# A change to a kernel

A Trainium2 kernel in raw Bass. Each change is traced through the code before it is run; then its result is given, and at the end why.

## The inputs

From the reference program:

~~~python
kernel_name = 'mk_cond_seq_d4_seqx_r4_77bd22'
~~~

The reference program's inputs, by name, type and shape:

~~~text
x: float32 [32, 256, 288]
cond_1152: float32 [32, 288]
L0_cond_w_mod: float32 [288, 1728]
L0_cond_b_mod: float32 [1728]
L0_cond_w_qkv: float32 [288, 864]
L0_cond_b_qkv: float32 [864]
L0_cond_g_q: float32 [18]
L0_cond_g_k: float32 [18]
L0_cond_w_proj: float32 [288, 288]
L0_cond_b_proj: float32 [288]
L0_cond_w1: float32 [288, 1152]
L0_cond_b1: float32 [1152]
L0_cond_w2: float32 [1152, 288]
L0_cond_b2: float32 [288]
L1_cond_qkv_w: float32 [288, 864]
L1_cond_qkv_b: float32 [864]
L1_cond_out_w: float32 [288, 288]
L1_cond_out_b: float32 [288]
L1_cond_w1: float32 [288, 1152]
L1_cond_b1: float32 [1152]
L1_cond_w2: float32 [1152, 288]
L1_cond_b2: float32 [288]
L1_cond_ada_w: float32 [288, 1728]
L1_cond_ada_b: float32 [1728]
L2_cond_w_qkv: float32 [288, 864]
L2_cond_b_qkv: float32 [864]
L2_cond_w_proj: float32 [288, 288]
L2_cond_b_proj: float32 [288]
L2_cond_qn_g: float32 [18]
L2_cond_qn_b: float32 [18]
L2_cond_kn_g: float32 [18]
L2_cond_kn_b: float32 [18]
L2_cond_w1: float32 [288, 1152]
L2_cond_b1: float32 [1152]
L2_cond_w2: float32 [1152, 288]
L2_cond_b2: float32 [288]
L2_cond_w_ada: float32 [288, 1728]
L2_cond_b_ada: float32 [1728]
L3_cond_P: float32 [288, 64]
L3_cond_W: float32 [2016, 288]
L3_cond_b: float32 [2016]
~~~

## The kernel

This version passes the check below. Parts that the changes do not touch are left out, as marked.

~~~python
from contextlib import ExitStack
import numpy as np
import concourse.bass as bass
from concourse import mybir
F32 = mybir.dt.float32
F32R = mybir.dt.float32r
I32 = mybir.dt.int32
ALU = mybir.AluOpType
ACT = mybir.ActivationFunctionType
AX = mybir.AxisListType
B, T, D = 32, 256, 288
H, HD = 16, 18
F = 4 * D
LAYERS = 3
P = 128
NT = T // P
# ... lines 17 to 25 left out
ROT = 64
# ... lines 27 to 40 left out
def build(nc, t):
    with ExitStack() as ctx:
        def sb(name, shape, dt=F32, at=ctx):
            return at.enter_context(nc.sbuf_tensor(name, shape, dt))
        def ps(name, shape):
            return ctx.enter_context(nc.psum_tensor(name, shape, F32))
        def sem(name):
            return ctx.enter_context(nc.semaphore(name))
        s = {name: sem(name) for name in PER_RUN}
        def wait(eng, name, run, k):
            value = upto(name, run, k)
            if not (isinstance(value, int) and value <= 0):
                eng.wait_ge(s[name], value)
        S = ps("S", [P, 4, 512])
        ABANK = [ps("A0", [P, 512]), ps("A1", [P, 512])]
        MBANK = [ps("M0", [P, 512]), ps("M1", [P, 512])]
        ident = sb("ident", [P, P])
# ... lines 58 to 60 left out
        mhalf = sb("mhalf", [P, 2])
# ... lines 62 to 65 left out
        preamble(nc, t, sem, S, ABANK, MBANK, ident, modT, U, UT, mhalf, low_rows, gates, expm)
# ... lines 67 to 136 left out
        w_in = sem("w_in")
        w_hi = sem("w_hi")
        w_lo = sem("w_lo")
        v_in = [sem("v_in0"), sem("v_in1")]
        v_hi = sem("v_hi")
        v_lo = sem("v_lo")
        p_in = sem("p_in")
        w_mean = sem("w_mean")
        w_step = sem("w_step")
        set_done = sem("set_done")
        dve_step = sem("dve_step")
# ... lines 148 to 175 left out
        def high_a(act, layer):
            act.wait_ge(w_in, 16 * NCH * (layer + 1))
            for c, (_, to) in enumerate(a_chunks(layer)):
                if c < KC and QK_EPS[layer] is not None:
                    act.wait_ge(w_mean, (layer // 2) * KC + c + 1)
                act.activation(to[0], arrive[c], ACT.Identity).then_inc(w_hi, 1)
        def high_m(act, layer, cs):
            for c in cs:
                _, rows, cols, to = m_chunks(layer)[c]
                act.wait_ge(v_in[c % V_RING], 16 * (layer * NCH // V_RING + c // V_RING + 1))
                act.activation(to[0], vst[c % V_RING][0:rows, 0:cols], ACT.Identity).then_inc(v_hi, 1)
        def low_mix(dve, to, stage):
            return dve.scalar_tensor_tensor(out=to, in0=to.bitcast(F32), scalar=low_rows[0:MIX, :], in1=stage, op0=ALU.mult, op1=ALU.add)
# ... lines 189 to 206 left out
        def center(dve, columns, rows):
            by_head = columns.rearrange("p (h d) -> p h d", d=HD)
            mean = sm[0:rows, 0:2 * H]
            weight_step(dve, dve.tensor_reduce(mean, by_head, AX.X, ALU.add))
            weight_step(dve, dve.tensor_scalar(mean, mean, -1.0 / HD, None, ALU.mult))
            weight_step(dve, dve.tensor_tensor(by_head, by_head, mean.unsqueeze(2).broadcast_to([rows, 2 * H, HD]), ALU.add))
# ... lines 213 to 228 left out
        for layer in range(LAYERS):
# ... lines 230 to 262 left out
            with ExitStack() as lc:
# ... lines 264 to 315 left out
                def _(pool):
                    def constants():
# ... lines 318 to 329 left out
                        pool.tensor_scalar(pick[:, :, :], pickf[:, :, :], 1.0, 0.0, ALU.mult, ALU.add).then_inc(set_done, 1)
                        pool.wait_ge(set_done, 14)
                    def A_mod(n, layer, first):
                        wait(pool, "a_xf", n, 0)
                        pool.tensor_copy(amod[:, :], modT[:, layer, 0:6, bass.ds(n - first, 1)].rearrange("p c b -> p (c b)")).then_inc(s["a_mod"], 1)
                    def M_mod(n):
                        wait(pool, "m_xf", n, 0)
                        pool.tensor_copy(mmod[:, :], modT[:, layer, 6:12, bass.ds(n - first, 1)].rearrange("p c b -> p (c b)")).then_inc(s["m_mod"], 1)
                    def A_rstd(n):
# ... lines 339 to 341 left out
                        pool.tensor_scalar(veA[:, :], mvA[:, :, 1], 1.0, 1e-6, ALU.mult, ALU.add).then_inc(s["a_ve"], 1)
                        wait(pool, "a_ve", n, 1)
                        pool.tensor_tensor(rsA[:, :], veA[:, :], mhalf[:, :], ALU.pow).then_inc(s["a_rs"], 1)
                    def M_rstd(n):
# ... lines 346 to 348 left out
                        pool.tensor_scalar(veM[:, :], mvM[:, :, 1], 1.0, 1e-6, ALU.mult, ALU.add).then_inc(s["m_ve"], 1)
                        wait(pool, "m_ve", n, 1)
                        pool.tensor_tensor(rsM[:, :], veM[:, :], mhalf[:, :], ALU.pow).then_inc(s["m_rs"], 1)
# ... lines 352 to 355 left out
                    def A_xh(n):
# ... lines 357 to 359 left out
                        pool.tensor_scalar(xh[:, :, :], xf[:, 0:FULL, :], 1.0, 0.0, ALU.mult, ALU.add).then_inc(s["a_xh"], 1)
                        wait(pool, "a_xf", n, 3)
                        constant_wait(pool)
                        pool.tensor_scalar(xm[0:KP, :], xf[0:KP, FULL, :], 1.0, 0.0, ALU.mult, ALU.add).then_inc(s["a_xh"], 1)
                    def M_xh(n):
                        wait(pool, "m_h", n, 0)
                        for c in range(KC):
# ... lines 367 to 369 left out
                            pool.tensor_scalar(to, of, 1.0, 0.0, ALU.mult, ALU.add).then_inc(s["m_xh"], 1)
# ... lines 371 to 376 left out
                    def M_residual(n):
# ... lines 378 to 382 left out
                        pool.tensor_tensor(xb[:, :, :], x1[:, :, :], gbM[:, :].unsqueeze(1).broadcast_to([P, NT, D]), ALU.add).then_inc(s["m_xb"], 1)
                    def M_hh(n, f):
# ... lines 385 to 388 left out
                        pool.tensor_scalar(hh[:, 2 * f:2 * f + m, :].rearrange("p m c -> p (m c)"), hf[:, f % 2, 0:m * T],
                                           1.0, 0.0, ALU.mult, ALU.add).then_inc(s["m_hh"], 1)
# ... lines 391 to 423 left out
                def _(act):
# ... lines 425 to 427 left out
                    def M_xf(n):
# ... lines 429 to 432 left out
                        for c in range(KC):
# ... lines 434 to 436 left out
                            act.activation(xf2[0:r, c, :], MBANK[c // 2][0:r, (c % 2) * T:(c % 2 + 1) * T], ACT.Identity,
                                           bias=mmod[0:r, c:c + 1], scale=mmod[0:r, 3 + c:4 + c]).then_inc(s["m_xf"], 1)
                    def A_xf(n, c):
# ... lines 440 to 445 left out
                        act.activation(xf[0:r, c, :], MBANK[1][0:r, (c % 2) * T:(c % 2 + 1) * T], ACT.Identity,
                                       bias=amod[0:r, c:c + 1], scale=amod[0:r, 3 + c:4 + c]).then_inc(s["a_xf"], 1)
                    def M_gelu(n, f):
# ... lines 449 to 454 left out
                        act.activation(hf[:, f % 2, 0:c], MBANK[f % 2][:, 0:c], ACT.Gelu if rot else ACT.Gelu_apprx_tanh).then_inc(s["m_hf"], 1)
                    def A_qkv(n, f):
# ... lines 457 to 465 left out
                        of = ABANK[f % 2][:, 0:D]
# ... lines 467 to 473 left out
                        act.activation(to, of, ACT.Identity).then_inc(s["a_qkvd"], 1)
                    def A_square(n):
# ... lines 476 to 478 left out
                        act.activation(sq, qk[:, :, :].rearrange("p t c -> p (t c)"), ACT.Square).then_inc(s["a_sq"], 1)
                    def A_hi(n, f):
                        wait(act, "a_T", n, 2 * f + 1)
                        act.activation(qT[:, 0, 2 * f:2 * f + 2, :].rearrange("p m c -> p (m c)"), S[:, 2 * f, :], ACT.Identity).then_inc(s["a_qhi"], 1)
                        wait(act, "a_T", n, 2 * f + 2)
                        act.activation(kT[:, 0, 2 * f:2 * f + 2, :].rearrange("p m c -> p (m c)"), S[:, 2 * f + 1, :], ACT.Identity).then_inc(s["a_khi"], 1)
                    def A_shift(n):
                        wait(act, "a_nmT", n, 1)
                        act.activation(nmT[:, :], S[:, 3, 0:T], ACT.Identity).then_inc(s["a_nmc"], 1)
                    def load_table(n, i, function):
                        wait(act, "a_warm", n, i)
                        act.activation(warm[:, i:i + 1], mhalf[:, 0:1], function).then_inc(s["a_warm"], 1)
                    def A_exp(n, p, g, h):
# ... lines 492 to 496 left out
                        act.activation(pT[:, g % 2, 2 * h:2 * h + 2, :], S[:, 2 * h:2 * h + 2, :], ACT.Exp, scale=float(HD) ** -0.5).then_inc(s["a_ex"], 1)
                    def A_ohi(n):
                        wait(act, "a_nT", n, 1)
                        act.activation(oh.rearrange("p m c -> p (m c)"), ABANK[0][:, :], ACT.Identity).then_inc(s["a_oh"], 1)
                        wait(act, "a_nT", n, 2)
                        act.activation(om[0:KP, :], ABANK[1][0:KP, 0:T], ACT.Identity).then_inc(s["a_oh"], 1)
                    def R_x(n):
                        b = n - first
                        wait(act, "r_T", b, 1)
                        act.activation(xf2[0:KP, 0:2, :].rearrange("p m c -> p (m c)"), MBANK[1][0:KP, :], ACT.Identity).then_inc(s["r_x"], 1)
                        wait(act, "r_T", b, 2)
                        act.activation(xf2[0:KP, 2, :], MBANK[0][0:KP, 0:T], ACT.Identity).then_inc(s["r_x"], 1)
                    def R_z(n):
                        wait(act, "r_z", n - first, 1)
                        act.activation(zT[:, :], MBANK[1][0:ROT, 0:T], ACT.Identity).then_inc(s["r_zs"], 1)
                    def R_y(n):
                        wait(act, "r_y", n - first, 1)
                        act.activation(yT[:, :], MBANK[0][0:ROT, 0:T], ACT.Identity).then_inc(s["r_ys"], 1)
# ... lines 515 to 582 left out
                def _(dve):
# ... lines 584 to 589 left out
                    def own(op):
                        op.then_inc(dve_step, 1)
                        state["k"] += 1
                        dve.wait_ge(dve_step, state["from"] + state["k"])
# ... lines 594 to 598 left out
                    def A_stats(n):
# ... lines 600 to 603 left out
                        own(op)
# ... lines 605 to 645 left out
                    def A_heads_sum(n):
                        wait(dve, "a_sq", qk_run(n), 1)
                        op = dve.tensor_reduce(nv[:, :], sq.rearrange("p (g d) -> p g d", d=HD), AX.X, ALU.add)
                        op.then_inc(s["a_hs"], 1)
                        wait(dve, "a_hs", qk_run(n), 1)
                    def A_heads_rstd(n):
                        own(dve.tensor_scalar(nv[:, :], nv[:, :], 1.0 / HD, eps, ALU.mult, ALU.add))
                        own(dve.tensor_scalar(ny[:, :].bitcast(I32), nv[:, :].bitcast(I32), 1, None, ALU.logical_shift_right))
                        own(dve.tensor_scalar(ny[:, :].bitcast(I32), ny[:, :].bitcast(I32), -1.0, float(NEWTON_MAGIC), ALU.mult, ALU.add))
                        for _ in range(3):
                            own(dve.scalar_tensor_tensor(out=na[:, :], in0=ny[:, :], scalar=-0.5, in1=ny[:, :], op0=ALU.mult, op1=ALU.mult))
                            own(dve.tensor_tensor(na[:, :], na[:, :], nv[:, :], ALU.mult))
                            own(dve.scalar_tensor_tensor(out=ny[:, :], in0=na[:, :], scalar=1.5, in1=ny[:, :], op0=ALU.add, op1=ALU.mult))
                    def A_heads_norm(n, m):
                        wait(dve, "a_T", n, 0)
                        by_head = qk.rearrange("p t (x h d) -> p t x h d", x=2, d=HD)
                        scale = ny[:, :].rearrange("p (t x h) -> p t x h", t=NT, x=2)
                        for x in range(2):
                            for j in range(NT):
                                to = ks[:, j, :, 0:HD] if x and not rot else by_head[:, j, x]
                                op = dve.tensor_tensor(to, by_head[:, j, x], scale[:, j, x].unsqueeze(2).broadcast_to([P, H, HD]), ALU.mult)
                        own(op)
                        if m is not None:
                            M_hl(m, 1)
                        if rot:
# ... lines 671 to 674 left out
                            own(step)
                            if m is not None:
                                M_hl(m, 2)
                        for x, slots_of in ((0, qs), (1, ks))[0:2 if rot else 1]:
                            for j in range(NT):
                                step = dve.tensor_tensor(slots_of[:, j, :, 0:HD], by_head[:, j, x],
                                                         (bet if rot else gam)[:, x * HD:(x + 1) * HD].unsqueeze(1).broadcast_to([P, H, HD]),
                                                         ALU.add if rot else ALU.mult)
# ... lines 683 to 707 left out
                    def A_oraw(n, i):
                        wait(dve, "a_oT", n, 0)
                        wait(dve, "a_pv", n, 2 * i + 2)
                        dve.tensor_copy(oraw[:, 2 * i:2 * i + 2, :].rearrange("p m c -> p (m c)"), ABANK[i][:, :]).then_inc(s["a_o"], 1)
                    def A_out(n):
                        for i in range(NT):
                            wait(dve, "a_oT", n, i + 1)
                            op = dve.reciprocal(rden[:, i, :], ABANK[i][:, :].rearrange("p (h d) -> p h d", h=H)[:, :, 0])
                        own(op)
                        for i in range(NT):
                            v = ABANK[i][:, :].rearrange("p (h d) -> p h d", h=H)
# ... lines 719 to 724 left out
                    def A_olo(n):
                        wait(dve, "a_oh", n, 1)
                        dve.tensor_tensor(ol.rearrange("p m c -> p (m c)"), ABANK[0][:, :],
                                          oh.rearrange("p m c -> p (m c)").bitcast(F32), ALU.subtract).then_inc(s["a_ol"], 1)
                        wait(dve, "a_oh", n, 2)
                        dve.tensor_tensor(om[REST:2 * REST, :], ABANK[1][REST:2 * REST, 0:T], om[REST:2 * REST, :].bitcast(F32),
                                          ALU.subtract).then_inc(s["a_ol"], 1)
                    def A_x1(n):
# ... lines 733 to 737 left out
                        for i in range(NT):
                            wait(dve, "a_pr", n, i + 1)
                            dve.tensor_tensor(x1[:, i, :], ABANK[i][:, 0:D], gA[:, :], ALU.mult).then_inc(s["a_prd"], 1)
                            wait(dve, "a_prd", n, i + 1)
                            dve.tensor_tensor(x1[:, i, :], x1[:, i, :], xa[:, i, :], ALU.add).then_inc(s["a_x1"], 1)
# ... lines 743 to 745 left out
                    def M_x2(n, i):
# ... lines 747 to 750 left out
                        own(dve.tensor_tensor(xo[:, i, :], MBANK[1 - i][:, 0:D], gM[:, :], ALU.mult))
                        dve.tensor_tensor(xo[:, i, :], xo[:, i, :], xb[:, i, :], ALU.add).then_inc(s["m_x2"], 1)
                    def R_x3(n):
                        wait(dve, "m_x2", n, 2)
                        wait(dve, "r_T", n - first, 2)
                        for i in range(NT):
                            wait(dve, "r_o", n - first, i + 1)
                            dve.tensor_tensor(xo[:, i, :], MBANK[1 - i][:, 0:D], xo[:, i, :], ALU.add).then_inc(s["r_x3"], 1)
# ... lines 759 to 846 left out
                def _(pe):
# ... lines 848 to 857 left out
                    def turn_chunk(x, bank, i, c):
                        of = x[:, i, c * P:min((c + 1) * P, WIDE)]
                        return pe.transpose(bank[0:KP if c == FULL else P, (c % 2) * T + i * P:(c % 2) * T + (i + 1) * P], of, ident[:, :])
# ... lines 861 to 866 left out
                    def A_turn(n, d, part):
# ... lines 868 to 874 left out
                        for c in ((0, 1), (2,))[part]:
                            for i in range(NT):
                                op = turn_chunk(xn, MBANK[1], i, c)
                        op.then_inc(s["a_xT"], 1)
                    def A_qkv(n, f):
# ... lines 880 to 886 left out
                        tokens(ABANK[f % 2][:, 0:D], (xh, xl, xm), wqkv, i, slice(part * D, (part + 1) * D)).then_inc(s["a_qkv"], 1)
                    def A_turn_quads(bank, x, f):
                        for q in range(2):
                            for i in range(NT):
                                op = pe.transpose(bank[:, q * T + i * P:q * T + (i + 1) * P],
                                                  x[:, i, 8 * f + 4 * q:8 * f + 4 * q + 4, :].rearrange("p h d -> p (h d)"), ident[:, :])
# ... lines 893 to 912 left out
                    def A_turn_max(n):
                        wait(pe, "a_nm", n, 1)
                        for t in range(NT):
                            op = pe.transpose(S[:, 3, t * P:(t + 1) * P], nm4[:, t, :, :].rearrange("p r h -> p (r h)"), ident[:, :])
# ... lines 917 to 933 left out
                    def A_pv(n, p, g):
# ... lines 935 to 940 left out
                        for i in range(NT):
                            for a in range(4):
                                op = pe.matmul(ABANK[g // 2][32 * a:32 * a + 32, (g % 2) * T:(g % 2 + 1) * T], V[:, i, 4 * g + a, :],
# ... lines 944 to 946 left out
                    def A_turn_o(n):
                        for i in range(NT):
                            if i == 0:
                                wait(pe, "a_o", n, 2)
                            for j in range(4):
                                op = pe.transpose(ABANK[i][:, j * P:(j + 1) * P], oraw[:, j, i * P:(i + 1) * P], ident[:, :])
                            op.then_inc(s["a_oT"], 1)
                    def A_turn_n(n):
                        wait(pe, "a_on", n, 4)
                        turn3(on, ABANK, "a_nT", n)
                    def A_proj(n):
                        wait(pe, "a_ol", n, 2)
                        for i in range(NT):
                            tokens(ABANK[i][:, 0:D], (oh, ol, om), wo, i, slice(0, D)).then_inc(s["a_pr"], 1)
                    def M_turn(n, nxt):
# ... lines 962 to 967 left out
                        turn3(xn2, MBANK, "m_xT", n)
                    def M_up_part(n, m, terms):
                        f, i = divmod(m, 2)
                        every = products((xh2, xl2, xm2), w1)
                        for j in terms:
# ... lines 973 to 977 left out
                            op = pe.matmul(MBANK[f % 2][:, i * T:(i + 1) * T], by[:, m * P:(m + 1) * P], of,
# ... lines 979 to 996 left out
                    def M_down(n, i, lo, hi):
# ... lines 998 to 1001 left out
                        for z in range(lo, hi):
# ... lines 1003 to 1008 left out
                            op = pe.matmul(MBANK[1 - i][:, 0:D], x[:, k, i * P:(i + 1) * P], wt[:, k, :],
# ... lines 1010 to 1012 left out
                    def R_turn(n, p=None):
# ... lines 1014 to 1016 left out
                        for c in range(KC):
                            for i in range(NT):
                                op = pe.transpose(MBANK[1 - c // 2][0:KP, (c % 2) * T + i * P:(c % 2) * T + (i + 1) * P],
                                                  xo[:, i, c * KP:(c + 1) * KP], ident[:, :])
                            if c:
                                op.then_inc(s["r_T"], 1)
                    def R_z(n):
                        wait(pe, "r_x", n - first, 2)
                        for k in range(KC):
                            op = pe.matmul(MBANK[1][0:ROT, 0:T], U[:, k, :], xf2[0:KP, k, :], start=(k == 0), stop=(k == KC - 1))
                        op.then_inc(s["r_z"], 1)
                    def R_y(n):
# ... lines 1029 to 1031 left out
                        pe.matmul(MBANK[0][0:ROT, 0:T], eb[:, :], zT[:, :], start=True, stop=True).then_inc(s["r_y"], 1)
                    def R_out(n):
                        wait(pe, "r_ys", n - first, 1)
                        for i in range(NT):
                            pe.matmul(MBANK[1 - i][:, 0:D], yT[:, i * P:(i + 1) * P], UT[:, :], start=True, stop=True).then_inc(s["r_o"], 1)
# ... lines 1037 to 1074 left out
                            A_turn(nxt, d, 1)
                        if a is not None:
                            if not rot:
                                down1(22, 27)
                            A_scoresT(a, 3)
                        if rot and d is not None:
                            R_turn(d, nxt)
                        if a is not None:
                            A_pv(a, p, 2)
                        if rot and d is not None:
                            R_z(d)
                        if m is not None and not rot:
                            M_turn(m, nxt)
                        if a is not None:
                            A_pv(a, p, 3)
                        if rot and d is not None:
                            R_y(d)
                        if p is not None:
                            if a is None and layer == 0:
                                pe.wait_ge(set_done, 14)
                            A_turn_qk(p)
                        if rot and d is not None:
                            R_out(d)
                        if a is not None:
                            A_turn_o(a)
                        if m is not None and rot:
                            M_turn(m, nxt)
                        if not rot:
                            first_up()
                        if a is not None:
                            A_turn_n(a)
                        score(0)
                        score(1)
                        if rot:
                            first_up()
                        up(2)
                        score(2)
                        if a is not None:
                            A_proj(a)
                        score(3)
                        up(3)
                        score(4)
                        up(4)
                        score(5)
                        if nxt is not None and p is None:
                            pe.wait_ge(w_lo, NCH * (layer + 1))
                        qkv(0)
                        qkv(1)
                        down0(0, 8)
                        score(6)
                        qkv(2)
                        score(7)
                        qkv(3)
                        down0(8, 16)
                        qkv(4)
                        if p is not None:
                            A_turn_max(p)
                        down0(16, 27)
                        qkv(5)
                    slots(pe, slot)
def preamble(nc, t, sem, S, ABANK, MBANK, ident, modT, U, UT, mhalf, low_rows, gates, expm):
    HB = B // 2
    with ExitStack() as ctx:
        def sb(name, shape, dt=F32):
            return ctx.enter_context(nc.sbuf_tensor(name, shape, dt))
        cT = sb("cT", [KP, KC, B])
        sT = sb("sT", [KP, KC, B])
        wmod = sb("wmod", [KP, 2, KC, 6 * D])
        bmodT = sb("bmodT", [P, LAYERS, 12])
        bgate = sb("bgate", [B, LAYERS, 2 * D])
        grow = sb("grow", [B, 2 * D])
        WJ = 16
        wr = sb("wr", [KP, KC, 2, WJ, ROT])
        bfull = sb("bfull", [P, ROT])
        sign = sb("sign", [P, ROT])
        Bm = sb("Bm", [P, HB, ROT])
        Nm = sb("Nm", [P, HB, ROT])
        Em = sb("Em", [P, HB, ROT])
        Fm = sb("Fm", [P, HB, ROT])
        Bk = sb("Bk", [P, HB, ROT])
# ... lines 1155 to 1166 stand in the diff
        dot = sb("dot", [P, 1])
# ... lines 1168 to 1173 stand in the diff
        wr_in = [sem("wr_in0"), sem("wr_in1")]
        silu = sem("silu")
        const = sem("const")
        mod_mm = sem("mod_mm")
        mod_out = sem("mod_out")
        gate_out = sem("gate_out")
        a_mm = sem("a_mm")
        a_done = sem("a_done")
        e_mm = sem("e_mm")
# ... lines 1183 to 1189 stand in the diff
        g_step = sem("g_step")
# ... lines 1191 to 1197 stand in the diff
        SQUARE_FROM = TAYLOR_FROM + sum(Q_TAYLOR)
# ... lines 1199 to 1205 stand in the diff
        @block.sync
        def _(sp):
            for to, ap in ((cT[:, :, :], t["cT"]), (bmodT[:, :, :], t["bmodT"]), (bfull[0:ROT, :], t["bfull"]),
                           (bfull[ROT:P, :], t["bfull"]), (G[0:ROT, :], t["PT"]), (G[ROT:P, :], t["PT"])):
                sp.dma_start(to, ap).then_inc(load, 16)
            for i in range(LAYERS):
                sp.dma_start(bgate[:, i, :], t["bgate"][i].partition_broadcast(B)).then_inc(load, 16)
            for i in range(LAYERS):
                if i >= 2:
                    sp.wait_ge(mod_mm, 2 * (i - 1))
                sp.dma_start(wmod[:, i % 2, :, :], t[i]["wmod"].rearrange("(k p) n -> p k n", p=KP)).then_inc(wm_in[i % 2], 16)
            for c in range(NJ):
                if c >= 2:
                    sp.wait_ge(a_mm, c - 1)
                sp.dma_start(wr[:, :, c % 2, :, :], t["wrot"].rearrange("(k p) j i -> p k j i", p=KP)[:, :, c * WJ:(c + 1) * WJ, :]).then_inc(wr_in[c % 2], 16)
            sp.wait_ge(e_up, 2 * (TAYLOR + SQUARINGS))
            for h in range(2):
                sp.dma_start(expm[h * HB:(h + 1) * HB].rearrange("b d e -> d b e"), Em[h * ROT:(h + 1) * ROT, :, :]).then_inc(e_out, 16)
            sp.wait_ge(gate_out, 16 * LAYERS)
            sp.wait_ge(e_out, 32)
        @block.gpsimd
        def _(pool):
            made = [0]
            def own(op):
                op.then_inc(const, 1)
                made[0] += 1
                pool.wait_ge(const, made[0])
            def keep(tile, rows, op, value, step=1, tilestep=-1):
# ... lines 1234 to 1248 stand in the diff
                keep(sign, rows, ALU.is_gt, -1.0, step=-1, tilestep=1)
                keep(sign, rows, ALU.not_equal, 0.0)
            own(pool.memset(low_rows[:, :], 0.0))
            own(pool.memset(low_rows[2 * REST:3 * REST, :], -1.0))
            own(pool.affine_select(out=low_rows[:, :], in_=low_rows[:, :], compare_op=ALU.not_equal, fill=-1.0, base=-(MIX - 1),
                                   pattern=[[0, 1]], channel_multiplier=1))
# ... lines 1255 to 1270 stand in the diff
                for j in steps_between(Q_FIRST + i * Q_MOD, Q_MOD):
                    length2(j)
                act.wait_ge(mod_out, 3 * i + 3)
                act.dma_start(gates[i], grow[:, :]).then_inc(gate_out, 16)
            for j in steps_between(A_FROM, NJ * Q_A):
                length2(j)
            for k in range(TAYLOR, 0, -1):
                i = TAYLOR - k
                if i == 0:
                    act.wait_ge(a_done, 3 * NJ)
                else:
                    act.wait_ge(e_up, 2 * i)
                act.mul(Bk[:, :, :], Bm[:, :, :], 1.0 / k).then_inc(e_k, 1)
                act.mul(Nk[:, :, :], Bm[:, :, :], -1.0 / k).then_inc(e_k, 1)
                if i < len(Q_TAYLOR):
                    for j in steps_between(TAYLOR_FROM + sum(Q_TAYLOR[:i]), Q_TAYLOR[i]):
                        length2(j)
            with act.Fori(0, SQUARINGS * Q_SQUARE) as j:
                length2(j + SQUARE_FROM)
            act.wait_ge(g_step, GS * ROT)
            act.activation(junk2[:, :], G[:, :], ACT.Square, accum_out=n2[:, :]).then_inc(u_n2, 1)
        @block.vector
        def _(dve):
            dve.wait_ge(const, CONSTS)
            dve.wait_ge(load, 16 * 9)
            vb = MBANK[1]
            def basis_step(j):
                count = [0]
                def own(op):
                    op.then_inc(g_step, 1)
                    count[0] += 1
# ... lines 1302 to 1323 stand in the diff
            for i in range(LAYERS):
                for j in steps_between(Q_FIRST + i * Q_MOD, Q_MOD):
                    basis_step(j)
                dve.wait_ge(mod_mm, 2 * i + 1)
                v = modT[:, i, :, :]
                dve.tensor_tensor(v, MBANK[0][:, 0:12 * B].rearrange("p (c b) -> p c b", b=B),
                                  bmodT[:, i, :].unsqueeze(2).broadcast_to([P, 12, B]), ALU.add).then_inc(mod_out, 1)
                dve.wait_ge(mod_out, 3 * i + 1)
                for c in (3, 9):
                    op = dve.tensor_scalar(v[:, c:c + 3, :], v[:, c:c + 3, :], 1.0, None, ALU.add)
                op.then_inc(mod_out, 1)
                dve.wait_ge(mod_mm, 2 * i + 2)
                if i:
                    dve.wait_ge(gate_out, 16 * i)
                for g in range(2):
                    op = dve.tensor_tensor(grow[:, g * D:(g + 1) * D], ABANK[g][0:B, 0:D], bgate[:, i, g * D:(g + 1) * D], ALU.add)
                op.then_inc(mod_out, 1)
            for c in range(NJ):
                for j in steps_between(A_FROM + c * Q_A, Q_A):
                    basis_step(j)
                dve.wait_ge(a_mm, c + 1)
                for h in range(2):
                    to = Bm[h * ROT:(h + 1) * ROT, :, c * WJ:(c + 1) * WJ]
                    at = A4[c % 4][h * ROT:(h + 1) * ROT, :].rearrange("p (j b) -> p b j", b=B)[:, h * HB:(h + 1) * HB, :]
                    op = dve.tensor_tensor(to, at, bfull[h * ROT:(h + 1) * ROT, c * WJ:(c + 1) * WJ].unsqueeze(1).broadcast_to([ROT, HB, WJ]), ALU.add)
                op.then_inc(a_done, 1)
                dve.wait_ge(a_done, 3 * c + 1)
                part = Bm[:, :, c * WJ:(c + 1) * WJ]
                dve.tensor_tensor(part, part, sign[:, c * WJ:(c + 1) * WJ].unsqueeze(1).broadcast_to([P, HB, WJ]), ALU.mult).then_inc(a_done, 1)
                dve.wait_ge(a_done, 3 * c + 2)
                dve.tensor_scalar(part, part, 2.0 ** -SQUARINGS, None, ALU.mult).then_inc(a_done, 1)
            dve.wait_ge(a_done, 3 * NJ)
            dve.tensor_scalar(Nm[:, :, :], Bm[:, :, :], -1.0, None, ALU.mult).then_inc(a_done, 1)
            dve.wait_ge(e_k, 2)
            dve.tensor_copy(Em[:, :, :], Bk[:, :, :]).then_inc(e_up, 1)
            dve.tensor_copy(Fm[:, :, :], Nk[:, :, :]).then_inc(e_up, 1)
            S2 = S[:, :, :].rearrange("p (x y) c -> p x (y c)", x=2)
            def flat(x):
                return x[:, :, :].rearrange("p b e -> p (b e)")
            for k in range(TAYLOR - 1, 0, -1):
                i = TAYLOR - k
                for j in steps_between(TAYLOR_FROM + sum(Q_TAYLOR[:i - 1]), Q_TAYLOR[i - 1]):
                    basis_step(j)
                dve.wait_ge(e_k, 2 * i + 2)
                dve.wait_ge(e_mm, i)
                for x, part, m in ((Em, 0, Bk), (Fm, 1, Nk)):
                    dve.scalar_tensor_tensor(out=flat(x), in0=S2[:, part, :], scalar=1.0 / k, in1=flat(m),
                                             op0=ALU.mult, op1=ALU.add).then_inc(e_up, 1)
            with dve.Fori(0, SQUARINGS) as i:
                for j in range(Q_SQUARE):
                    basis_step(i * Q_SQUARE + (SQUARE_FROM + j))
                dve.wait_ge(e_mm, i + TAYLOR)
                dve.wait_ge(e_up, 2 * i + 2 * TAYLOR)
                for x, part in ((Em, 0), (Fm, 1)):
                    dve.scalar_tensor_tensor(out=flat(x), in0=flat(x), scalar=2.0, in1=S2[:, part, :],
# ... lines 1379 to 1385 stand in the diff
            dve.wait_ge(g_step, end + 2)
            dve.scalar_tensor_tensor(out=q[0][0:ROT, :], in0=dot[0:ROT, :], scalar=-1.0, in1=rt[0:ROT, :], op0=ALU.mult, op1=ALU.mult).then_inc(g_step, 1)
            dve.wait_ge(g_step, end + 3)
            dve.tensor_scalar(UT[:, :], G[0:ROT, :], q[0][0:ROT, :], None, ALU.mult).then_inc(g_step, 1)
            dve.wait_ge(u_mm, 2)
            dve.tensor_copy(U[:, :, :], ABANK[0][0:KP, 0:KC * ROT].rearrange("p (k e) -> p k e", k=KC)).then_inc(g_step, 1)
# ... lines 1392 to 1399 stand in the diff
            for i in range(LAYERS):
                pe.wait_ge(wm_in[i % 2], 16 * (i // 2 + 1))
                if i:
                    pe.wait_ge(mod_out, 3 * i)
                for c, part in enumerate((0, 1, 3, 4)):
                    spread(Q_FIRST + i * Q_MOD + c)
                    for e in range(KC):
                        at = slice((3 * c + e) * B, (3 * c + e + 1) * B)
                        of = slice(part * D + e * P, min(part * D + (e + 1) * P, (part + 1) * D))
                        for k in range(KC):
                            if e < FULL:
                                op = pe.matmul(MBANK[0][:, at], wmod[:, i % 2, k, of], sT[:, k, :], start=(k == 0), stop=(k == KC - 1))
                            else:
                                for r in range(0, P, REST):
                                    op = pe.matmul(MBANK[0][r:r + REST, at], wmod[:, i % 2, k, of], sT[:, k, :],
                                                   start=(k == 0), stop=(k == KC - 1), tile_position=(0, r))
                op.then_inc(mod_mm, 1)
                for g, part in enumerate((2, 5)):
                    spread(Q_FIRST + i * Q_MOD + 4 + g)
                    for k in range(KC):
                        op = pe.matmul(ABANK[g][0:B, 0:D], sT[:, k, :], wmod[:, i % 2, k, part * D:(part + 1) * D], start=(k == 0), stop=(k == KC - 1))
                op.then_inc(mod_mm, 1)
            for c in range(NJ):
                pe.wait_ge(wr_in[c % 2], 16 * (c // 2 + 1))
                for j in range(WJ):
                    if j % (WJ // Q_A) == 0:
                        spread(A_FROM + c * Q_A + j // (WJ // Q_A))
                    for h in range(2):
                        for k in range(KC):
                            op = pe.matmul(A4[c % 4][h * ROT:(h + 1) * ROT, j * B:(j + 1) * B], wr[:, k, c % 2, j, :], sT[:, k, :],
                                           start=(k == 0), stop=(k == KC - 1))
                op.then_inc(a_mm, 1)
            pe.wait_ge(a_done, 3 * NJ + 1)
            def products(left_e, left_f, columns):
                work = [(x, part, lhs, b) for x, part, lhs in ((Em, 0, left_e), (Fm, 2, left_f)) for b in range(HB)]
                for at, (x, part, lhs, b) in enumerate(work):
                    for c, j in enumerate(columns):
                        if at == 3 + c * len(work) // len(columns):
                            spread(j)
                    for h in range(2):
                        rows = slice(h * ROT, (h + 1) * ROT)
                        bank = part + b * ROT // 512
                        to = b * ROT % 512
                        op = pe.matmul(S[rows, bank, to:to + ROT], lhs[rows, b, :], x[rows, b, :], start=True, stop=True)
                return op
            for k in range(TAYLOR - 1, 0, -1):
                i = TAYLOR - k
                pe.wait_ge(e_up, 2 * i)
                products(Nm, Bm, steps_between(TAYLOR_FROM + sum(Q_TAYLOR[:i - 1]), Q_TAYLOR[i - 1])).then_inc(e_mm, 1)
            with pe.Fori(0, SQUARINGS) as i:
                pe.wait_ge(e_up, 2 * i + 2 * TAYLOR)
                pe.nop(nofuse=True)
                products(Fm, Em, [i * Q_SQUARE + (SQUARE_FROM + j) for j in range(Q_SQUARE)]).then_inc(e_mm, 1)
            pe.wait_ge(g_step, GS * ROT)
            pe.matmul(ABANK[1][:, 0:ROT], house_row[:, :], sg[:, :], start=True, stop=True).then_inc(u_mm, 1)
            pe.wait_ge(g_step, GS * ROT + 4)
            for k in range(KC):
                op = pe.transpose(ABANK[0][0:KP, k * ROT:(k + 1) * ROT], UT[:, k * KP:(k + 1) * KP], ident[0:ROT, 0:ROT])
            op.then_inc(u_mm, 1)
_LAYER = [
    dict(wmod="w_mod", bmod="b_mod", wqkv="w_qkv", bqkv="b_qkv", gq="g_q", gk="g_k", wo="w_proj", bo="b_proj", w1="w1", b1="b1", w2="w2", b2="b2"),
    dict(wmod="ada_w", bmod="ada_b", wqkv="qkv_w", bqkv="qkv_b", wo="out_w", bo="out_b", w1="w1", b1="b1", w2="w2", b2="b2"),
    dict(wmod="w_ada", bmod="b_ada", wqkv="w_qkv", bqkv="b_qkv", gq="qn_g", bq="qn_b", gk="kn_g", bk="kn_b", wo="w_proj", bo="b_proj", w1="w1", b1="b1", w2="w2", b2="b2"),
]
def kernel(**inputs):
    import concourse.bacc as _bacc
    from concourse.bass_utils import run_bass_kernel_spmd as _run
    nc = _bacc.Bacc("TRN2", target_bir_lowering=False, num_devices=1)
    arrays = {}
    def give(name, a):
        a = np.ascontiguousarray(a)
        name = f"in_{name}_dram"
        arrays[name] = a
        return nc.dram_tensor(name, a.shape, mybir.dt.from_np(a.dtype), kind="ExternalInput").ap()
    t = {"x": give("x", inputs["x"])}
    c = np.asarray(inputs["cond_1152"])
    t["cT"] = give("cT", c.T.reshape(KC, KP, B).transpose(1, 0, 2))
    bm, bg = [], []
    for i, names in enumerate(_LAYER):
        p = f"L{i}_cond_"
# ... lines 1480 to 1507 left out
~~~

## The check

Each version is built for the chip and then run in the instruction-level simulator with its race detector on. The run must end, and the outputs must be finite and agree with the reference within bounds. A version can fail by a data race, a semaphore race, a deadlock, NaN or inf, wrong values, a read of memory that it has not written, or a refusal by the build. The simulator fills memory that was never written with NaN and refuses most reads of bytes that still belong to an earlier tile.

## Change 1, to the kernel above

~~~diff
--- before.py
+++ after.py
@@ -1155,12 +1155,13 @@
         Nk = sb("Nk", [P, HB, ROT])
         blockones = sb("blockones", [P, P])
         house_row = sb("house_row", [P, P])
-        eye2 = sb("eye2", [P, ROT])
+        eye2 = sb("eye2", [P, ROT + 1])
+        sel = sb("sel", [P, P])
         after = sb("after", [P, ROT])
-        mask = sb("mask", [P, ROT + D])
+        flat_rows = sb("flat_rows", [P, 1])
+        half = sb("half", [P, 1])
         house = sb("house", [P, 1])
         G = sb("G", [P, D])
-        mk = sb("mk", [P, D])
         vs = sb("vs", [P, D])
         junk = sb("junk", [P, D])
         junk2 = sb("junk2", [P, D])
@@ -1168,6 +1169,8 @@
         n2 = sb("n2", [P, 1])
         rt = sb("rt", [P, 1])
         sg = sb("sg", [P, ROT])
+        sv = sb("sv", [P, 1])
+        sw = sb("sw", [P, 1])
         q = [sb(f"q{i}", [P, 1]) for i in range(7)]
         load = sem("load")
         wm_in = [sem("wm_in0"), sem("wm_in1")]
@@ -1183,7 +1186,7 @@
         e_up = sem("e_up")
         e_k = sem("e_k")
         e_out = sem("e_out")
-        g_mk = sem("g_mk")
+        g_sel = sem("g_sel")
         g_vb = sem("g_vb")
         g_n2 = sem("g_n2")
         g_rt = sem("g_rt")
@@ -1191,7 +1194,7 @@
         u_mm = sem("u_mm")
         u_n2 = sem("u_n2")
         u_rt = sem("u_rt")
-        CONSTS = 26
+        CONSTS = 27
         Q_FIRST, Q_MOD, Q_A, Q_TAYLOR, Q_SQUARE = 2, 6, 4, (2, 2, 2, 2, 2), 2
         A_FROM = Q_FIRST + LAYERS * Q_MOD
         TAYLOR_FROM = A_FROM + ROT // 16 * Q_A
@@ -1199,7 +1202,7 @@
         assert len(Q_TAYLOR) == TAYLOR - 1 and SQUARE_FROM + SQUARINGS * Q_SQUARE == ROT
         def steps_between(start, count):
             return range(start, start + count)
-        GS = 12
+        GS = 11
         A4 = [S[:, i, :] for i in range(4)]
         NJ = ROT // WJ
         block = ctx.enter_context(nc.Block())
@@ -1234,15 +1237,15 @@
                 view = tile[rows[0]:rows[1], :]
                 own(pool.affine_select(out=view, in_=view, compare_op=op, fill=value, base=0,
                                        pattern=[[tilestep, view.shape[1]]], channel_multiplier=step))
-            for tile, value in ((ident, 0.0), (blockones, 0.0), (house_row, 0.0), (eye2, 0.0), (after, -1.0), (mask, 1.0),
-                                (mhalf, -0.5), (house, 0.0), (sign, 1.0)):
+            for tile, value in ((ident, 0.0), (blockones, 0.0), (house_row, 0.0), (eye2, 0.0), (after, -1.0), (flat_rows, 1.0),
+                                (mhalf, -0.5), (half, 0.5), (house, 0.0), (sign, 1.0)):
                 own(pool.memset(tile[:, :], value))
             keep(ident, (0, P), ALU.not_equal, 1.0)
             own(pool.memset(blockones[0:ROT, 0:ROT], 1.0))
             own(pool.memset(blockones[ROT:P, ROT:P], 1.0))
-            own(pool.memset(house_row[ROT:ROT + 1, :], 1.0))
-            own(pool.memset(mask[ROT:P, 0:ROT], 0.0))
-            own(pool.memset(house[ROT:P, :], 1.0))
+            own(pool.memset(house_row[ROT:ROT + 1, :], 2.0))
+            own(pool.memset(flat_rows[ROT:P, :], 0.0))
+            own(pool.memset(house[ROT:P, :], 2.0))
             for rows in ((0, ROT), (ROT, P)):
                 keep(eye2, rows, ALU.not_equal, 1.0)
                 keep(after, rows, ALU.is_gt, 0.0)
@@ -1255,16 +1258,21 @@
             assert made[0] == CONSTS
             with pool.Fori(0, ROT) as j:
                 pool.wait_ge(g_n2, j + 1)
-                pool.tensor_tensor(rt[:, :], n2[:, :], mhalf[:, 0:1], ALU.pow).then_inc(g_rt, 1)
+                pool.tensor_tensor(rt[:, :], n2[:, :], half[:, :], ALU.pow).then_inc(g_rt, 1)
             pool.wait_ge(u_n2, 1)
             pool.tensor_tensor(rt[:, :], n2[:, :], mhalf[:, 0:1], ALU.pow).then_inc(u_rt, 1)
         @block.scalar
         def _(act):
+            def select(j):
+                act.activation(sel[:, :], blockones[:, :], ACT.Identity, scale=eye2[:, bass.ds(j, 1)]).then_inc(g_sel, 1)
+            act.wait_ge(const, CONSTS)
+            select(0)
             act.wait_ge(load, 16 * 9)
             act.activation(sT[:, :, :], cT[:, :, :], ACT.Silu).then_inc(silu, 1)
             def length2(j):
-                act.wait_ge(g_step, j * GS + 2)
+                act.wait_ge(g_step, j * GS + 1)
                 act.activation(junk2[:, :], vs[:, :], ACT.Square, accum_out=n2[:, :]).then_inc(g_n2, 1)
+                select(j + 1)
             for j in steps_between(0, Q_FIRST):
                 length2(j)
             for i in range(LAYERS):
@@ -1302,22 +1310,20 @@
                     dve.wait_ge(g_step, j * GS + count[0])
                 def col(tile):
                     return tile[:, bass.ds(j, 1)]
-                own(dve.scalar_tensor_tensor(out=mk[:, :], in0=G[:, :], scalar=col(eye2), in1=mask[:, bass.ds(ROT - j, D)],
-                                             op0=ALU.mult, op1=ALU.mult))
                 dve.wait_ge(g_vb, j + 1)
                 own(dve.tensor_copy(vs[:, :], vb[:, 0:D]))
                 own(dve.scalar_tensor_tensor(out=junk[:, :], in0=vs[:, :], scalar=1.0, in1=G[:, :],
                                              op0=ALU.mult, op1=ALU.mult, accum_out=dot[:, :]))
-                own(dve.tensor_scalar(q[1][:, :], col(vs), 0.0, 2.0, ALU.is_ge, ALU.mult))
-                own(dve.tensor_scalar(col(sg), q[1][:, :], -1.0, house[:, :], ALU.add, ALU.mult))
+                own(dve.tensor_scalar(col(sg), col(vs), 0.0, -0.5, ALU.is_ge, ALU.add))
+                own(dve.scalar_tensor_tensor(out=sv[:, :], in0=col(vs), scalar=house[:, :], in1=col(sg), op0=ALU.mult, op1=ALU.mult))
+                own(dve.scalar_tensor_tensor(out=sw[:, :], in0=col(G), scalar=house[:, :], in1=col(sg), op0=ALU.mult, op1=ALU.mult))
                 dve.wait_ge(g_rt, j + 1)
-                own(dve.scalar_tensor_tensor(out=q[2][:, :], in0=n2[:, :], scalar=rt[:, :], in1=col(sg), op0=ALU.mult, op1=ALU.mult))
-                own(dve.scalar_tensor_tensor(out=q[3][:, :], in0=col(vs), scalar=q[2][:, :], in1=n2[:, :], op0=ALU.mult, op1=ALU.add))
+                own(dve.scalar_tensor_tensor(out=q[3][:, :], in0=sv[:, :], scalar=rt[:, :], in1=n2[:, :], op0=ALU.mult, op1=ALU.add))
                 own(dve.reciprocal(q[4][:, :], q[3][:, :]))
-                own(dve.scalar_tensor_tensor(out=q[5][:, :], in0=col(G), scalar=q[2][:, :], in1=dot[:, :], op0=ALU.mult, op1=ALU.add))
+                own(dve.scalar_tensor_tensor(out=q[5][:, :], in0=sw[:, :], scalar=rt[:, :], in1=dot[:, :], op0=ALU.mult, op1=ALU.add))
                 own(dve.tensor_scalar(q[6][:, :], q[5][:, :], q[4][:, :], col(after), ALU.mult, ALU.mult))
-                own(dve.tensor_tensor(col(vs), col(vs), q[2][:, :], ALU.add))
                 own(dve.scalar_tensor_tensor(out=G[:, :], in0=vs[:, :], scalar=q[6][:, :], in1=G[:, :], op0=ALU.mult, op1=ALU.add))
+                own(dve.tensor_scalar(col(G), col(G), flat_rows[:, :], None, ALU.mult))
                 assert count[0] == GS
             for j in steps_between(0, Q_FIRST):
                 basis_step(j)
@@ -1379,7 +1385,7 @@
                                              op0=ALU.mult, op1=ALU.add).then_inc(e_up, 1)
             dve.wait_ge(u_mm, 1)
             end = GS * ROT
-            dve.tensor_tensor(junk[0:ROT, 0:ROT], ABANK[1][0:ROT, 0:ROT], eye2[0:ROT, :], ALU.mult).then_inc(g_step, 1)
+            dve.tensor_tensor(junk[0:ROT, 0:ROT], ABANK[1][0:ROT, 0:ROT], eye2[0:ROT, 0:ROT], ALU.mult).then_inc(g_step, 1)
             dve.wait_ge(g_step, end + 1)
             dve.tensor_reduce(dot[0:ROT, :], junk[0:ROT, 0:ROT], AX.X, ALU.add).then_inc(g_step, 1)
             dve.wait_ge(u_rt, 1)
@@ -1392,8 +1398,9 @@
         @block.tensor
         def _(pe):
             def spread(j):
-                pe.wait_ge(g_step, j * GS + 1)
-                pe.matmul(MBANK[1][:, 0:D], blockones[:, :], mk[:, :], start=True, stop=True).then_inc(g_vb, 1)
+                pe.wait_ge(g_sel, j + 1)
+                pe.wait_ge(g_step, j * GS)
+                pe.matmul(MBANK[1][:, 0:D], sel[:, :], G[:, :], start=True, stop=True).then_inc(g_vb, 1)
             pe.wait_ge(silu, 1)
             for j in steps_between(0, Q_FIRST):
                 spread(j)
~~~

### Trace

1. The diff, hunk by hunk.
   - Buffers: `eye2` grows to [P, 65]; `sel` [P, P], `flat_rows`, `half`, `sv` and `sw` are new; `mask` and `mk` go.
   - Semaphores: `g_mk` goes and `g_sel` arrives.
   - Counts: `CONSTS` 26 to 27, `GS` 12 to 11.
   - Pool constants: `flat_rows` is 1 above and 0 below partition 64; `half` is 0.5; the nonzero values of `house_row` and `house` become 2.0.
   - Pool loop: `rt` is now `n2` to the power 0.5.
   - ACT: `select(j)` writes `sel`; select(0) comes first, then one follows each `length2`, which now waits for `j * GS + 1`.
   - DVE `basis_step`: the `mk`, `q[1]`, `q[2]` and `col(vs)` updates go; `sv`, `sw` and a final `col(G)` multiply arrive.
   - DVE tail: `eye2` is sliced to 0:ROT.
   - PE `spread`: waits on `g_sel` and `g_step`, then multiplies `sel` by `G` into `MBANK[1]`.

2. Pool count. The old memset list has nine tiles; the new one has ident, blockones, house_row, eye2, after, flat_rows, mhalf, half, house, sign, which is ten. The single memset of `mask` is replaced one for one by that of `flat_rows`. One more `own` gives 27, so `assert made[0] == CONSTS` agrees.

3. DVE count. The `own` calls are: copy to vs 1, dot 2, sg 3, sv 4, sw 5, q[3] 6, reciprocal 7, q[5] 8, q[6] 9, G 10, col(G) 11. That meets `assert count[0] == GS`. Step 0 ends at 11, step 31 at 352, step 63 at 704. The tail uses `end = GS * ROT`, and its increments end+1 to end+4 are unchanged in number, so `pe.wait_ge(g_step, GS * ROT + 4)` still follows the write of `UT`.

4. Does `sel` pick the right row? `sel[p, m] = blockones[p, m] * eye2[p, j]`, so the product row m is G[j] for m below 64 and G[64 + j] above. This is the row that `blockones` times `mk` gave, except for the mask. Old `mask` zeroed, in the lower half only, columns c with ROT-j+c < ROT, that is c < j. In the new code each step c ends with `col(G)` times `flat_rows`, so lower-half columns 0 to j-1 are already zero at step j. The two agree.

5. Do the formulas agree? `sg` is now is_ge minus 0.5, that is ±0.5, in both halves. In the lower half `sv` = vs_j·2·(±0.5) = |vs_j|, and `sw` = ±G_j. Old `q[2]` was n2·n2^-0.5·sign = ±|v|; now `rt` = |v|. So q[3] = |vs_j|·|v| + n2 and q[5] = ±G_j·|v| + dot match the old values. In the upper half `house` is 0, leaving n2 and dot, the projection step, with `flat_rows` 1 keeping G.

6. The old code added `q[2]` to `col(vs)` before the G update; is its loss harmful? Only column j of G differs, only where `q[2]` is nonzero, which is the lower half. That column is then multiplied by 0. It would be read later only as a column below a later j, which the mask used to zero in vs, or as `col(G)` at its own step, which is past. Rows at or above j get `after` = 0, so their zeroed entries feed nothing. The final `n2` of lower rows changes, but `rt[0:ROT, :]` and `G[0:ROT, :]` are what the tail reads. Columns 64 to 287 remain there in any case. The difference closes.

7. The sign extraction at the end: `house_row` row 64 is 2.0 and others 0, so `ABANK[1]` gets 2·(±0.5) = ±1 from row 64 of `sg`. Upper rows of `sg` are now ±0.5 rather than 0, but they meet zero weights. All 64 columns are written. Same result.

8. The first trip. Is `G` loaded before PE reads it? `pe.wait_ge(g_step, 0)` is met at once, and select(0) precedes `act.wait_ge(load, 16 * 9)`, so neither orders the DMA. The suspicion is serious because the old wait on the DVE `mk` step did carry it. However, `pe.wait_ge(silu, 1)` stands before the first spread, and the Silu activation follows the load wait. Six loads plus three `bgate` loads give 9·16 = 144, the full sum. G is ordered through `silu`. Also select(0) reads `blockones` and `eye2` after `act.wait_ge(const, CONSTS)`, so both are written.

9. WAR on `sel`. select(j+1) follows `length2(j)`, which waits for `g_step` j·11+1; that increment is the vs copy, which follows `dve.wait_ge(g_vb, j + 1)`, posted by the spread matmul itself. At j = 31 it is 342, after g_vb reaches 32. The reader is finished. RAW: spread(j) waits for g_sel j+1, and select(j) makes that value; only ACT increments it.

10. WAR on `MBANK[1]` and `G`. spread(j) waits for j·11, all of step j-1, so the copy from `vb` and both G writes are complete. DVE's G writes at counts 10 and 11 of step j follow g_vb j+1. DVE and PE therefore never touch the bank together: DVE reads it only after the matmul's own increment. The other printed preamble matmuls use `MBANK[0]`, `ABANK` and `S`.

11. `n2`, `rt`, `vs`. ACT writes `n2` for step j after the vs copy of step j, which is after all reads of step j-1. Pool reads `n2` after g_n2 and DVE waits g_rt j+1 before q[3]. The next `rt` write needs the next g_n2, hence step j finished. DVE no longer writes `vs` mid-step, so ACT's read faces only the next copy, behind g_rt. `sv` and `sw` are completed by `own` before use.

12. Bounds. The last length2 is j = 63, so select(64) reads column 64 of `eye2`; the tile has 65 columns, all memset, and the affine predicate p - c is nonzero there. In the ACT loop the largest index is SQUARE_FROM + SQUARINGS·Q_SQUARE - 1 + 1 = 64. In bounds, and that last `sel` has no reader.

13. Deadlock? spread(j) now needs ACT's select(j), placed directly after length2(j-1), before any `mod_out`, `a_done` or `e_up` wait. Step j-1's completion already required length2(j-1). At the layer 0 boundary, spread(8) needs g_sel 9, made in length2(7) before `act.wait_ge(mod_out, 3)`. No new cycle arises.

14. Legality. `scale` as a [P, 1] pointer is an accepted ACTIVATE operand, as the Trainium skill's ScalarE page says. Its column offset comes from a register in the loop; DVE's pointer scalars already used `col(...)` that way, but ACT's acceptance is not shown by a printed line, a small residual. Pool operands are all SBUF. Vector tensor inputs start at partition 0, so no quadrant clash. Space: 1408 + 1152 bytes go, while 512 plus a few small columns come.

15. Weighing: no fault was found. The riskiest new access is PE's read of `G` at spread(0), closed by `pe.wait_ge(silu, 1)`; next is the reuse of `sel`, closed by the wait for `j * GS + 1`. The remaining doubt is the register-held `scale` offset. The forecast is a pass.

Verdict before the run: it passes the check (chance of passing: 88 in 100).

### Result

The version passed the check.

## Why change 1 passed

A near version failed with a data race:

~~~text
PsumBankConflict: PSUM bank conflict (core 0): Activation READ(M1) and the earlier DVE READ(M1) both use PSUM bank 7, partitions 0-31, and nothing orders them: the earlier instruction is DVE instruction #1 and engine Activation is only synchronized with DVE instructions through #0.
[cut]
~~~

From that version to this one (the hunks that bear on the fault; 3 others are left out):

~~~diff
--- before.py
+++ after.py
@@ -1270,6 +1271,6 @@
             act.activation(sT[:, :, :], cT[:, :, :], ACT.Silu).then_inc(silu, 1)
             def length2(j):
-                act.wait_ge(g_vb, j + 1)
-                act.activation(junk2[:, :], MBANK[1][:, 0:D], ACT.Square, accum_out=n2[:, :]).then_inc(g_n2, 1)
+                act.wait_ge(g_step, j * GS + 1)
+                act.activation(junk2[:, :], vs[:, :], ACT.Square, accum_out=n2[:, :]).then_inc(g_n2, 1)
                 select(j + 1)
             for j in steps_between(0, Q_FIRST):
@@ -1311,8 +1312,9 @@
                     return tile[:, bass.ds(j, 1)]
                 dve.wait_ge(g_vb, j + 1)
-                own(dve.scalar_tensor_tensor(out=junk[:, :], in0=vb[:, 0:D], scalar=1.0, in1=G[:, :],
+                own(dve.tensor_copy(vs[:, :], vb[:, 0:D]))
+                own(dve.scalar_tensor_tensor(out=junk[:, :], in0=vs[:, :], scalar=1.0, in1=G[:, :],
                                              op0=ALU.mult, op1=ALU.mult, accum_out=dot[:, :]))
-                own(dve.tensor_scalar(col(sg), col(vb), 0.0, -0.5, ALU.is_ge, ALU.add))
-                own(dve.scalar_tensor_tensor(out=sv[:, :], in0=col(vb), scalar=house[:, :], in1=col(sg), op0=ALU.mult, op1=ALU.mult))
+                own(dve.tensor_scalar(col(sg), col(vs), 0.0, -0.5, ALU.is_ge, ALU.add))
+                own(dve.scalar_tensor_tensor(out=sv[:, :], in0=col(vs), scalar=house[:, :], in1=col(sg), op0=ALU.mult, op1=ALU.mult))
                 own(dve.scalar_tensor_tensor(out=sw[:, :], in0=col(G), scalar=house[:, :], in1=col(sg), op0=ALU.mult, op1=ALU.mult))
                 dve.wait_ge(g_rt, j + 1)
~~~

The easiest place to break is `MBANK[1]`, which PE writes and DVE reads, while ACT needs the same row for its Square. Only DVE reads the bank here. `own(dve.tensor_copy(vs[:, :], vb[:, 0:D]))` empties it once, and `length2` waits `act.wait_ge(g_step, j * GS + 1)`, the completion of that copy, before it squares `vs` from SBUF. At j = 31 that value is 342. PE returns to the bank only after `j * GS`, the whole previous step.

In the near version `length2` waited only `g_vb` for `j + 1` and read `MBANK[1][:, 0:D]`, while DVE, released by the same `g_vb`, read `vb`. The message reports exactly this: Activation READ(M1) and DVE READ(M1) in bank 7, unordered. DVE instruction #1 is likely the `junk` product; the `sg` and `sv` reads before `g_rt` had the same exposure.

The rule that decides it comes from the message, and the PSUM page agrees: two engines on one bank and quadrant collide, two reads included. The page reports wrong data on trn2 for that; the near version on a chip is not run. The passing kernel before the change was protected by the same copy into `vs`.

The trace in hindsight. The forecast was right. Steps 9 and 11 decided it: ACT's wait for `j * GS + 1` follows the copy, 342 at j = 31, and ACT then reads `vs`. The recounts hold: 27 constants, 11 own calls, 704 at the end of step 63, 144 on `load`, columns up to 64 in a 65-column `eye2`. One gap remains: step 10 paired only DVE with PE on `MBANK[1]`, and no step named the ACT and DVE read pair that the near version met. Step 14's doubt about a register-held offset in ACT's `scale` is settled for the build and the simulator by the pass; on a chip it is not run.

To carry over. When an edit changes which engines take a matmul result, check that no two engines read its PSUM bank and quadrant unordered, even when both only read; a shared wait on the matmul's increment orders neither reader against the other.
